# A change to a kernel

A Trainium2 kernel in raw Bass. Each change is traced through the code before it is run; then its result is given, and at the end why.

## The inputs

From the reference program:

~~~python
kernel_name = 'mk_decoder_preln_d2_seqx_r8_7e9d53'
~~~

The reference program's inputs, by name, type and shape:

~~~text
x: float32 [64, 64, 128]
ctx_1024: float32 [64, 64, 128]
L0_attn_log_Lam_real: float32 [64]
L0_attn_Lam_imag: float32 [64]
L0_attn_B_real: float32 [64, 128]
L0_attn_B_imag: float32 [64, 128]
L0_attn_C_real: float32 [128, 64]
L0_attn_C_imag: float32 [128, 64]
L0_attn_D: float32 [128]
L0_attn_log_dt: float32 [1]
L0_attn_W_out: float32 [128, 128]
L0_attn_b_out: float32 [128]
L0_ffn_centroids: float32 [8, 128]
L0_ffn_routing_bias: float32 [8]
L0_ffn_Wfc_r: float32 [8, 512, 128]
L0_ffn_Wproj_r: float32 [8, 128, 512]
L0_ffn_Wfc_sh: float32 [2, 512, 128]
L0_ffn_Wproj_sh: float32 [2, 128, 512]
L1_attn_Wq: float32 [512, 128]
L1_attn_Wk: float32 [512, 128]
L1_attn_Wv: float32 [1024, 128]
L1_attn_Wg: float32 [1024, 128]
L1_attn_Wo: float32 [128, 1024]
L1_attn_gn_weight: float32 [1024]
L1_attn_gn_bias: float32 [1024]
L1_xattn_wq: float32 [128, 128]
L1_xattn_bq: float32 [128]
L1_xattn_wk: float32 [128, 128]
L1_xattn_bk: float32 [128]
L1_xattn_wv: float32 [128, 128]
L1_xattn_bv: float32 [128]
L1_ffn_Wg: float32 [128, 8]
L1_ffn_bg: float32 [8]
L1_ffn_W1: float32 [8, 128, 512]
L1_ffn_b1: float32 [8, 512]
L1_ffn_W2: float32 [8, 512, 128]
L1_ffn_b2: float32 [8, 128]
~~~

## The kernel

This version passes the check below. Parts that the changes do not touch are left out, as marked.

~~~python
from contextlib import ExitStack
import math
import numpy as np
import concourse.bass as bass
from concourse import mybir
F32 = mybir.dt.float32
F32R = mybir.dt.float32r
I32 = mybir.dt.int32
ACT = mybir.ActivationFunctionType
ALU = mybir.AluOpType
AXIS = mybir.AxisListType
P = 128
D = 128
BATCH, SEQ = 64, 64
TOKENS = BATCH * SEQ
TILES = TOKENS // P
EPS = 1e-5
def need(eng, sem, value):
    if isinstance(value, int) and value <= 0:
        return
    eng.wait_ge(sem, value)
def skewed(eng, items, depth, step, unroll=2, peeled=1, between=None):
    for s in range(peeled * unroll):
        step(s // unroll, s % unroll)
    if between:
        between()
    with eng.Fori(peeled, items // unroll) as i:
        for k in range(unroll):
            step(i, k)
    for s in range(items, items + depth):
        step(s // unroll, s % unroll)
def live(m, items):
    return not isinstance(m, int) or 0 <= m < items
class Program:
# ... lines 35 to 40 left out
        self.X = self.sbuf("X", [P, TILES, D])
        self.stats = self.sbuf("stats", [P, TILES, 6])
        self.mean = self.sbuf("mean", [P, TILES])
        self.rstd = self.sbuf("rstd", [P, TILES])
        self.var = self.sbuf("var", [P, TILES])
        self.minus_half = self.sbuf("minus_half", [P, TILES])
        self.ident = self.sbuf("ident", [P, P])
# ... lines 48 to 53 left out
    def indirect_transfers(self, groups):
        before, self.indirect_count = self.indirect_count, self.indirect_count + 16 * TOP_K * GTILES * groups // 2
        return self.indirect_done, before
# ... lines 57 to 64 left out
            @block.sync
            def _(sp):
                for low, high in zip(starts, ends):
                    sp.sem_clear(range(low, high))
    def sbuf(self, name, shape, dt=F32, ctx=None):
        return (ctx or self.ctx).enter_context(self.nc.sbuf_tensor(name, shape, dt))
# ... lines 71 to 77 stand in the diff
        var, minus_half, now = g.var, g.minus_half, FIRST if split else TILES
        step = g.sem(f"{name}_ln_stat_step")
        var_ready = g.sem(f"{name}_ln_var_ready")
        filled = g.sem(f"{name}_ln_minus_half_filled")
        rstd_ready = g.sem(f"{name}_ln_rstd_ready")
        st = g.stats
        with nc.Block() as block:
            @block.vector
            def _(dve):
                dve.tensor_tensor(g.mean[:], st[:, :, 1], st[:, :, 4], ALU.add)
                dve.tensor_tensor(diff[:], st[:, :, 1], st[:, :, 4], ALU.subtract)
                dve.tensor_tensor(var[:], st[:, :, 2], st[:, :, 5], ALU.add).then_inc(step, 1)
                dve.wait_ge(step, 1)
                dve.tensor_scalar(g.mean[:], g.mean[:], 0.5, None, ALU.mult)
                dve.tensor_tensor(diff[:], diff[:], diff[:], ALU.mult)
                dve.tensor_scalar(var[:], var[:], 1.0 / D, EPS, ALU.mult, ALU.add).then_inc(step, 1)
                dve.wait_ge(step, 2)
                dve.scalar_tensor_tensor(out=var[:], in0=diff[:], scalar=0.25, in1=var[:],
                                         op0=ALU.mult, op1=ALU.add).then_inc(var_ready, 1)
                if vector:
                    vector(dve)
            if sync:
# ... lines 100 to 105 stand in the diff
                pool.wait_ge(filled, 1)
                pool.wait_ge(var_ready, 1)
                pool.tensor_tensor(g.rstd[:, 0:now], var[:, 0:now], minus_half[:, 0:now], ALU.pow)\
                    .then_inc(rstd_ready, 1)
def rest_of_rstd(g, pool, ready):
    pool.tensor_tensor(g.rstd[:, FIRST:TILES], g.var[:, FIRST:TILES], g.minus_half[:, FIRST:TILES], ALU.pow)\
        .then_inc(ready, 1)
GROUP = 4
GROUPS = TILES // GROUP
# ... lines 115 to 123 left out
def ssm_tables(g, t):
    nc, dram = g.nc, g.dram
    with ExitStack() as ctx:
        def sb(name, shape, dt=F32):
            return g.sbuf(f"ssm_{name}", shape, dt, ctx)
# ... lines 129 to 140 left out
        step = g.sem("ssm_table_step")
# ... lines 142 to 145 left out
        with nc.Block() as block:
            @block.sync
            def _(sp):
                def load_x():
                    for i in range(4):
                        sp.dma_start(g.X[:, 8 * i:8 * i + 8, :],
                                     dram["x"].rearrange("(i p) d -> p i d", p=P)[:, 8 * i:8 * i + 8, :])\
                            .then_inc(t["x_loaded"][i], 16)
                projection.sync(sp, load_x)
            @block.scalar
            def _(act):
# ... lines 157 to 168 left out
                for dst, src in loads:
                    act.dma_start(dst, src).then_inc(loaded, 16)
# ... lines 171 to 174 left out
                nc.scalar.activation(mag[:], lam[:], ACT.Exp, scale=-1.0).then_inc(mag_ready, 1)
# ... lines 176 to 245 left out
            def _(pe):
                def fold():
                    pe.wait_ge(loaded, 16 * 14)
                    pe.wait_ge(c_ready, 1)
                    pe.matmul(folded[0][:, 0:D], c_re_im[:], w_out[:], start=True, stop=True)
                    pe.matmul(folded[1][:, 0:D], c_im_re[:], w_out[:], start=True, stop=True).then_inc(fold_done, 1)
                projection.tensor(pe, fold)
def ssm_phase(g):
    nc = g.nc
    with ExitStack() as ctx:
        def sb(name, shape):
            return g.sbuf(f"ssm_{name}", shape, ctx=ctx)
# ... lines 258 to 264 left out
        xn = [sb(f"xn{k}", [P, GROUP, D]) for k in range(2)]
# ... lines 266 to 275 left out
        S = {k: g.sem(f"ssm_{k}") for k in names}
        batch = lambda ap: ap.rearrange("p (b t) -> p b t", t=SEQ)
        over = lambda ap: ap.unsqueeze(1).to_broadcast([P, GT // SEQ, SEQ])
        N = GROUPS
        with nc.Block() as block:
            @block.vector
            def _(dve):
                def layernorm(s):
# ... lines 284 to 290 left out
                    last.then_inc(S["xn_ready"], 1)
                layernorm(0)
                for s in range(N + 2):
# ... lines 294 to 314 left out
                    if 0 <= m < N:
                        dve.wait_ge(S["out_in_psum"], m + 1)
                        dve.wait_ge(S["bias_added"], m + 1)
                        tiles = g.X[:, GROUP * m:GROUP * m + GROUP, :]
                        dve.tensor_tensor(tiles, bank_o[m % 2][:].rearrange("p (j d) -> p j d", d=D), tiles,
                                          ALU.add).then_inc(S["x_updated"], 1)
                        dve.wait_ge(S["x_updated"], m + 1)
# ... lines 322 to 324 left out
            def _(pool):
                rest_of_rstd(g, pool, S["rstd_ready"])
                for s in range(N + 1):
# ... lines 328 to 333 left out
                    if s < N:
# ... lines 335 to 338 left out
                        pool.tensor_tensor(tiles, tiles, t["b_out"][:].unsqueeze(1).to_broadcast([P, GROUP, D]),
                                           ALU.add).then_inc(S["bias_added"], 1)
            @block.scalar
            def _(act):
                for s in range(N):
                    act.wait_ge(S["xnT_in_psum"], s + 1)
                    need(act, S["out_in_psum"], s - 2)
                    nc.scalar.activation(xnT[s % 3][:], bank_t[s % 2][:], ACT.Copy).then_inc(S["xnT_ready"], 1)
            @block.tensor
            def _(pe):
                def transpose(s):
                    pe.wait_ge(S["xn_ready"], s + 1)
                    need(pe, S["xnT_ready"], s - 1)
                    for j in range(GROUP):
                        last = pe.transpose(bank_t[s % 2][:, j * P:(j + 1) * P], xn[s % 2][:, j, :], g.ident[:])
                    last.then_inc(S["xnT_in_psum"], 1)
                transpose(0)
                for s in range(N + 2):
# ... lines 357 to 368 left out
                    if s < N:
                        pe.wait_ge(S["xnT_ready"], s + 1)
# ... lines 371 to 376 left out
HEADS, HEAD = 16, 8
QUAD = 4
QUADS = BATCH // QUAD
QKEYS = QUAD * SEQ
OCT = 8
OCTS = BATCH // OCT
OKEYS = OCT * SEQ
OTILES = OKEYS // P
class ContextProjection:
# ... lines 386 to 395 left out
    def sync(self, sp, between):
        dram = self.g.dram
        for dst, src in ((self.wk, "xa_wk"), (self.wv, "xa_wv"), (self.bk, "L1_xattn_bk")):
            sp.dma_start(dst[:], dram[src]).then_inc(self.weights, 16)
        def step(i, k):
            s = 2 * i + k
            need(sp, self.done, 2 * (s - 1))
            sp.dma_start(self.ctxT[k][:], dram["ctxT"][:, bass.ds(s * OCT, OCT), :]).then_inc(self.loaded[k], 16)
        skewed(sp, OCTS, 0, step, between=between)
    def tensor(self, pe, between):
        pe.wait_ge(self.weights, 48)
        def step(i, k):
            s = 4 * i + k
            octet, row = k // 2, k % 2 * QUAD
            pe.wait_ge(self.loaded[octet], 16 * (i + 1))
            need(pe, self.copied, s - 1)
            pe.matmul(self.bank_k[k % 2][:, 0:QKEYS], self.wk[:], self.ctxT[octet][:, row:row + QUAD, :],
                      start=True, stop=True)
            for b in range(QUAD):
                for half in range(2):
                    last = pe.matmul(self.bank_v[k % 2][64 * half:64 * half + 64, b, :],
                                     self.ctxT[octet][:, row + b, :], self.wv[:], start=True, stop=True)
            last.then_inc(self.done, 1)
        skewed(pe, QUADS, 0, step, 4, peeled=2, between=between)
    def scalar(self, act):
        act.wait_ge(self.weights, 48)
        g = self.g
        def step(i, k):
            s = 2 * i + k
            act.wait_ge(self.done, s + 1)
            g.nc.scalar.activation(g.kT[:, bass.ds(s * QKEYS, QKEYS)], self.bank_k[k][:, 0:QKEYS], ACT.Identity,
                                   bias=self.bk[:])
            g.nc.scalar.activation(g.v_twice[:, bass.ds(s * QUAD, QUAD), :], self.bank_v[k][:], ACT.Copy)\
                .then_inc(self.copied, 1)
        skewed(act, QUADS, 0, step)
def attention(g, name, projected):
    nc, dram, kT, v_twice = g.nc, g.dram, g.kT, g.v_twice
    with ExitStack() as ctx:
        def sb(n, shape):
            return g.sbuf(f"{name}_{n}", shape, ctx=ctx)
        if projected:
            wq, bq, bv = sb("wq", [D, D]), sb("bq", [D, 1]), sb("bv", [P, D])
            q = [sb(f"q{k}", [D, P]) for k in range(2)]
        else:
            v_rows = [sb(f"v_rows{k}", [P, OCT, D]) for k in range(2)]
# ... lines 441 to 460 stand in the diff
        S = {k: g.sem(f"{name}_{k}") for k in names}
        k_loaded = [g.sem(f"{name}_k_loaded{k}") for k in range(2)]
# ... lines 463 to 484 stand in the diff
                if projected:
                    for dst, src in ((wq[:], dram["xa_wq"]), (bq[:], dram["L1_xattn_bq"]),
                                     (bv[:], dram["L1_xattn_bv"].to_broadcast([P, D]))):
                        sp.dma_start(dst, src).then_inc(S["weights_loaded"], 16)
                def step(i, k):
                    j = 2 * i + k
                    if isinstance(j, int) and j == 1:
                        sp.wait_ge(S["second_cleared"], 1)
                    need(sp, S["scores_in_psum"], OTILES * (j - 1))
                    if not (isinstance(j, int) and j == 0):
                        for h in range(HEADS):
                            load_keys(sp, k, j, h)
                    if not projected:
                        need(sp, S["v_diag_ready"], j - 1)
                        for half in range(2):
                            sp.dma_start(v_rows[k][half * SEQ:(half + 1) * SEQ, :, :],
                                         dram["ctx"].rearrange("b t d -> t b d")[:, bass.ds(j * OCT, OCT), :])\
# ... lines 502 to 504 left out
            def _(pool):
                for k in range(2):
                    pool.memset(v_diag[k][:], 0.0).then_inc(S["v_cleared"], 1)
                pool.memset(ones[:], 1.0).then_inc(S["v_cleared"], 1)
                pool.wait_ge(S["v_cleared"], 3)
                for k in range(2):
                    for half in range(2):
                        pool.memset(v_diag[k][half * SEQ:(half + 1) * SEQ, :, :, half, HEAD:HEAD + 1], 1.0)\
                            .then_inc(S["ones_set"], 1)
                pool.wait_ge(S["ones_set"], 4)
                pool.memset(k_diag[1][:], 0.0).then_inc(S["second_cleared"], 1)
                pool.wait_ge(S["second_cleared"], 1)
                if projected:
                    pool.wait_ge(S["weights_loaded"], 48)
                def step(i, k):
                    j = 2 * i + k
# ... lines 521 to 528 stand in the diff
                        src = src.rearrange("p b (h c d) -> p b h c d", c=2, d=HEAD)[:, :, :, half, :]
# ... lines 530 to 567 stand in the diff
                        need(dve, S["shifted"], m - 1)
                        dve.tensor_reduce(top[b][:], bank_s[b][:], AXIS.X, ALU.max).then_inc(S["top_ready"], 1)
                        dve.wait_ge(S["top_ready"], m + 1)
                        need(dve, S["probT_in_psum"], m - 1)
                        dve.tensor_tensor(prob[b][:], bank_s[b][:],
                                          top[b][:].unsqueeze(2).to_broadcast([P, HEADS, SEQ]), ALU.subtract)\
                            .then_inc(S["shifted"], 1)
                    m = s - 5
                    if live(m, N):
                        dve.wait_ge(S["x_updated"], m + 1)
                        dve.bn_stats(g.stats[:, m, :], g.X[:, m, :])
                skewed(dve, N, 5, step, UNROLL)
            @block.scalar
# ... lines 581 to 588 stand in the diff
                        nc.scalar.activation(xnT[k % 2][:], bank_x[:, 0:P], ACT.Copy).then_inc(S["xnT_ready"], 1)
                    if projected and live(s, N):
                        act.wait_ge(S["q_in_psum"], s + 1)
                        need(act, S["scores_in_psum"], s - 1)
                        nc.scalar.activation(qT[k % 2][:], bank_x[:, P:2 * P], ACT.Identity, bias=bq[:])\
                            .then_inc(S["q_ready"], 1)
                    m = s - 2
                    if live(m, N):
                        act.wait_ge(S["probT_in_psum"], m + 1)
                        need(act, S["mixed_in_psum"], m - 1)
                        nc.scalar.activation(probT[k % 2][:], bank_t[:], ACT.Copy).then_inc(S["probT_ready"], 1)
                    m, b = s - 1, (k - 1) % 2
                    if live(m, N):
# ... lines 602 to 631 stand in the diff
                        pe.matmul(bank_x[:, P:2 * P], wq[:], xnT[k % 2][:], start=True, stop=True)\
                            .then_inc(S["q_in_psum"], 1)
                    m, b = s - 2, (k - 2) % 2
                    if live(m, N):
                        pe.wait_ge(S["exp_ready"], m + 1)
                        need(pe, S["probT_ready"], m)
                        for hp in range(HEADS // 2):
                            last = pe.transpose(bank_t[:, hp, :],
                                                prob[b][:, 2 * hp:2 * hp + 2, :].rearrange("p h t -> p (h t)"),
                                                g.ident[:])
                        last.then_inc(S["probT_in_psum"], 1)
                    m, b = s - 3, (k - 3) % 2
# ... lines 644 to 649 stand in the diff
                            for row in range(2):
                                last = pe.matmul(
                                    bank_o[64 * row:64 * row + 64, 18 * hp:18 * hp + 18],
                                    probT[b][:, hp, 64 * row:64 * row + 64],
                                    v_diag[octet][:, 2 * ((k - 3) % OTILES) + row, hp, :, :].rearrange("p c d -> p (c d)"),
                                    start=True, stop=True)
                        last.then_inc(S["mixed_in_psum"], 1)
                skewed(pe, N, 3, step, UNROLL)
R_HEADS, R_KEY, R_VAL = 8, 64, 128
def retention_tables():
    freq = 1.0 / 10000.0 ** (np.arange(0, R_KEY, 2, dtype=np.float32) / np.float32(R_KEY))
    angle = (np.arange(P) % SEQ).astype(np.float32)[:, None] * freq[None, :].astype(np.float32)
    cos, sin = np.cos(angle.astype(np.float64)), np.sin(angle.astype(np.float64))
    gamma = 1.0 - np.exp2(-5.0 - np.arange(R_HEADS))
    rel = np.arange(SEQ)[None, :] - np.arange(SEQ)[:, None]
# ... lines 665 to 668 left out
def retention_phase(g):
    nc, dram = g.nc, g.dram
    with ExitStack() as ctx:
        def sb(n, shape):
            return g.sbuf(f"ret_{n}", shape, ctx=ctx)
        def ring(n, shape, size=2):
            return [sb(f"{n}{k}", shape) for k in range(size)]
        H, HP, W = R_HEADS, R_HEADS // 2, R_HEADS * R_VAL
# ... lines 677 to 686 left out
        xn, shift = ring("xn", [P, D]), sb("shift", [P, TILES])
# ... lines 688 to 692 left out
        var, rstd = ring("var", [P, H]), ring("rstd", [P, H])
        minus_half = sb("minus_half", [P, H])
        gate, gated = ring("gate", [R_VAL, H, 2 * P]), ring("gated", [R_VAL, H, P])
        ps_qk, ps_vg, ps_t, ps_o = (ctx.enter_context(nc.psum_tensor(f"ret_ps{k}", [P, 1024], F32))
# ... lines 697 to 703 left out
        S = {k: g.sem(f"ret_{k}") for k in names}
        N, UNROLL = TILES, 4
        DVE_HEADS = H // 2
        heads = lambda ap: ap.rearrange("p (h c) -> p h c", c=R_VAL)
# ... lines 708 to 712 left out
        def load(sp):
            for dst, src in ((wv, "ret_wv"), (wqk, "ret_wqk"), (cos, "ret_cos"), (sin, "ret_sin"),
                             (decay, "ret_decay"), (wg, "ret_wg"), (wo, "ret_wo"), (gn_w, "ret_gn_w"),
                             (gn_b, "ret_gn_b")):
                sp.dma_start(dst[:], dram[src]).then_inc(S["loaded"], 16)
        row_statistics(g, "ret", load, split=True)
        with nc.Block() as block:
            @block.gpsimd
            def _(pool):
# ... lines 722 to 725 left out
                def step(i, k):
                    s = UNROLL * i + k
                    m, b = s - 2, k % 2
                    if live(m, N):
                        pool.wait_ge(S["var_ready"], m + 1)
                        need(pool, S["normed_ready"], m - 1)
                        pool.tensor_tensor(rstd[b][:], var[b][:], minus_half[:], ALU.pow).then_inc(S["rstd_ready"], 1)
                    if live(s, N):
                        pool.wait_ge(S["turned_ready"], s + 1)
                        pool.tensor_tensor(qk[k % 2][:], qk[k % 2][:], turned[k % 2][:], ALU.add)\
                            .then_inc(S["qk_ready"], 1)
                skewed(pool, N, 2, step, UNROLL)
            @block.vector
            def _(dve):
                def shifts(tiles):
                    dve.scalar_tensor_tensor(out=shift[:, tiles], in0=g.mean[:, tiles], scalar=-1.0,
                                             in1=g.rstd[:, tiles], op0=ALU.mult, op1=ALU.mult)\
                        .then_inc(S["shift_ready"], 1)
# ... lines 744 to 748 left out
                dve.tensor_reduce(wv_mean[:], wv[:], AXIS.X, ALU.add).then_inc(S["wv_step"], 1)
# ... lines 750 to 752 left out
                dve.tensor_tensor(wv[:], wv[:], wv_mean[:].unsqueeze(2).to_broadcast([D, H, R_VAL]),
                                  ALU.subtract).then_inc(S["wv_ready"], 1)
                flat_wv = wv[:].rearrange("p h c -> p (h c)")
                for low, full, high, ready in ((wqk_low[:], wqk[:], wqk_high[:], S["wqk_high_ready"]),
# ... lines 757 to 759 left out
                    dve.tensor_tensor(low, full, high, ALU.subtract).then_inc(S["w_low_ready"], 1)
                def step(i, k):
# ... lines 762 to 771 left out
                    if live(m, N):
                        dve.wait_ge(S["square_ready"], m + 1)
                        need(dve, S["rstd_ready"], m - 1)
                        dve.tensor_reduce(var[b][:], square[:], AXIS.X, ALU.add).then_inc(S["sum_ready"], 1)
# ... lines 776 to 779 left out
                    if live(m, N):
                        dve.wait_ge(S["qk_in_psum"], m + 1)
                        need(dve, S["qkT_in_psum"], m - 1)
                        src = ps_qk[:].rearrange("p (a e) -> p a e", e=R_KEY)
# ... lines 784 to 787 left out
                    if live(m, N):
                        dve.wait_ge(S["out_in_psum"], m + 1)
                        dve.tensor_tensor(g.X[:, m, :], ps_vg[:, 0:D], g.X[:, m, :], ALU.add)\
                            .then_inc(S["x_updated"], 1)
# ... lines 792 to 815 left out
                    if live(m, N):
                        dve.wait_ge(S["x_updated"], m + 1)
# ... lines 818 to 834 left out
            def _(act):
# ... lines 836 to 841 left out
                act.wait_ge(S["shift_ready"], 1)
                def step(i, k):
                    first, nearest = UNROLL * i + k, k
                    ahead, place = first - 1, (k - 1) % UNROLL
                    s, k = first - 2, (k - 2) % UNROLL
                    m = s - 2
                    if live(m, N):
                        act.wait_ge(S["mixed_in_psum"], m + 1)
                        need(act, S["sum_ready"], m)
                        nc.scalar.activation(square[:], heads(ps_o[:]), ACT.Square).then_inc(S["square_ready"], 1)
# ... lines 852 to 857 left out
                    if live(s, N):
                        act.wait_ge(S["v_in_psum"], s + 1)
                        need(act, S["mixed_in_psum"], s - 1)
                        nc.scalar.activation(v[k % 2][:], heads(ps_vg[:]), ACT.Copy).then_inc(S["v_ready"], 1)
                    m, half = s - 1, (k - 1) % 2
# ... lines 863 to 868 left out
                    if live(ahead, N):
                        act.wait_ge(S["xnT_in_psum"], ahead + 1)
# ... lines 871 to 874 left out
                    if live(first, N):
                        need(act, S["xnT_in_psum"], first - 1)
                        nc.scalar.activation(xn[nearest % 2][:], g.X[:, first, :], ACT.Identity,
                                             bias=shift[:, bass.ds(first, 1)], scale=g.rstd[:, bass.ds(first, 1)])\
                            .then_inc(S["xn_ready"], 1)
                    m = s - 2
                    if live(m, N):
                        act.wait_ge(S["normedT_in_psum"], m + 1)
                        need(act, S["out_in_psum"], m - 1)
                        for h in range(DVE_HEADS, H):
                            last = nc.scalar.activation(gated[k % 2][:, h, :].rearrange("p (r t) -> p r t", r=2),
                                                        of_head(ps_t, h), ACT.Identity,
                                                        bias=gn_b[:, h:h + 1], scale=gn_w[:, h:h + 1])
                        last.then_inc(S["affine_act"], 1)
                skewed(act, N, 4, step, UNROLL, peeled=2, between=lambda: act.wait_ge(S["shift_ready"], 2))
            @block.tensor
            def _(pe):
# ... lines 892 to 908 left out
                def step(i, k):
                    ahead, even = UNROLL * i + k, k % 2
# ... lines 911 to 931 left out
                    if live(m, N):
                        pe.wait_ge(S["gated_ready"], m + 1)
                        pe.wait_ge(S["gate_ready"], m + 2 if live(s, N) else min(m + 2, N))
                        if not live(s, N):
                            pe.wait_ge(S["x_updated"], m)
# ... lines 937 to 954 left out
                    if live(m, N):
                        if not live(s, N):
                            pe.wait_ge(S["qkT_ready"], m + 1)
                        for hp in range(HP):
                            for side, row in ((0, 0), (1, 1), (0, 1), (1, 0)):
                                dims, batch = slice(64 * side, 64 * side + 64), slice(64 * row, 64 * row + 64)
# ... lines 961 to 964 left out
                    if live(m, N):
                        if live(s, N):
                            pe.wait_ge(S["v_ready"], s + 1)
                        else:
                            pe.wait_ge(S["x_updated"], s - 2)
# ... lines 970 to 989 left out
                    if live(ahead, N):
                        pe.wait_ge(S["xn_ready"], ahead + 1)
                        need(pe, S["turned_ready"], ahead)
                        pe.transpose(ps_qk[:, 0:P], xn[even][:], g.ident[:]).then_inc(S["xnT_in_psum"], 1)
# ... lines 994 to 1003 left out
EXPERTS, FFN = 8, 512
FT = FFN // P
BIG = 1.0e38
TOP_K = 2
MOVED = 4
# ... lines 1009 to 1013 left out
def route(g, name, spec, f):
    nc, dram = g.nc, g.dram
    with ExitStack() as own:
        def sb(n, shape):
            return g.sbuf(f"{name}_{n}", shape, ctx=own)
        by_token = [P, TILES, EXPERTS]
        gate_w, gate_b = sb("gate_w", [D, EXPERTS]), sb("gate_b", [P, EXPERTS])
        rank, before, all_ones = sb("rank", [P, EXPERTS]), sb("before", [P, P]), sb("all_ones", [P, P])
        parts, N = spec["parts"], f["tiles"]
        PTILES, V = TILES // parts, parts * EXPERTS
        by_expert = [P, V, PTILES]
        tile_starts, tile_numbers = sb("tile_starts", [P, TILES]), sb("tile_numbers", [1, N])
        xn, xnT = [sb(f"xn_tile{k}", [P, D]) for k in range(4)], [sb(f"xnT{k}", [D, P]) for k in range(4)]
        zeros = sb("zeros", [P, 1024])
        logit, key, score, both = sb("logit", by_token), sb("key", by_token), sb("score", by_token), sb("both", by_token)
        first, second, place = sb("first", by_token), sb("second", by_token), sb("place", by_token)
        top, rec = sb("top", [P, TILES]), sb("rec", [P, TILES])
        ones_row, per_tile, running, over = (sb(k, by_expert) for k in ("ones_row", "per_tile", "running", "over"))
        earlier, count, tiles = sb("earlier", [P, V]), sb("count", [P, V]), sb("tiles", [P, V])
        tile_end, offset = sb("tile_end", [P, V]), sb("offset", [P, V])
        ended, owner = sb("ended", [1, N, EXPERTS]), sb("tile_owner", [1, N])
        bank_x = [own.enter_context(nc.psum_tensor(f"{name}_xT_psum{k}", [P, 512], F32)) for k in range(4)]
# ... lines 1036 to 1040 left out
        S = {k: g.sem(f"{name}_r_{k}") for k in names}
# ... lines 1042 to 1047 left out
        def load(sp):
            for dst, src in loads:
                sp.dma_start(dst, src).then_inc(S["loaded"], 16)
        row_statistics(g, name, load, split=True)
        with nc.Block() as block:
            @block.sync
            def _(sp):
                for dst, src in f["loads"]:
                    sp.dma_start(dst, src).then_inc(f["loaded"], 16)
                sp.wait_ge(S["zeros_set"], 1)
                width = zeros.shape[1]
                for slots in f["slots_x"]:
                    flat = slots.rearrange("(p a) d -> p (a d)", p=P)
                    for c in range(N * D // width):
                        sp.dma_start(flat[:, width * c:width * c + width], zeros[:]).then_inc(S["slots_zeroed"], 16)
                sp.wait_ge(S["slots_zeroed"], 16 * parts * (N * D // width))
            @block.vector
            def _(dve):
# ... lines 1066 to 1070 left out
                def xn_step(i, k):
                    s = 4 * i + k
                    if live(s, TILES):
                        need(dve, S["xnT_in_psum"], s - 3)
                        dve.tensor_scalar(xn[k][:], g.X[:, s, :], g.mean[:, bass.ds(s, 1)],
                                          g.rstd[:, bass.ds(s, 1)], ALU.subtract, ALU.mult)\
                            .then_inc(S["xn_ready"], 1)
# ... lines 1078 to 1143 left out
                for part in range(parts):
                    rows = place[:, tiles_of(part), :]
# ... lines 1146 to 1161 left out
            def _(pool):
                rest_of_rstd(g, pool, S["rstd_ready"])
                pool.memset(zeros[:], 0.0).then_inc(S["zeros_set"], 1)
                pool.memset(all_ones[:], 1.0).then_inc(S["constants_set"], 1)
                pool.memset(f["owner"][:], 0).then_inc(S["constants_set"], 1)
                pool.memset(ones_row[:], 1.0).then_inc(S["constants_set"], 1)
                pool.memset(earlier[:], 0.0).then_inc(S["constants_set"], 1)
            @block.scalar
            def _(act):
                def step(i, k):
                    s = 4 * i + k
                    act.wait_ge(S["xnT_in_psum"], s + 1)
                    need(act, S["logits_in_psum"], s - 3)
                    nc.scalar.activation(xnT[k][:], bank_x[k][:, 0:P], ACT.Copy).then_inc(S["xnT_ready"], 1)
                    if spec["shared"]:
                        nc.scalar.activation(f["xnT"][:, bass.ds(s * P, P)], bank_x[k][:, 0:P], ACT.Copy)\
                            .then_inc(S["kept"], 1)
# ... lines 1179 to 1190 left out
                def step(i, k):
                    s = 4 * i + k
                    if live(s, TILES):
                        pe.wait_ge(S["xn_ready"], s + 1)
                        need(pe, S["kept"] if spec["shared"] else S["xnT_ready"], s - 3)
                        pe.transpose(bank_x[k][:, 0:P], xn[k][:], g.ident[:]).then_inc(S["xnT_in_psum"], 1)
                    m, b = s - 2, (k - 2) % 4
                    if live(m, TILES):
                        pe.wait_ge(S["xnT_ready"], m + 1)
                        pe.matmul(bank_l[:, m, :], xnT[b][:], gate_w[:], start=True, stop=True)\
                            .then_inc(S["logits_in_psum"], 1)
# ... lines 1202 to 1206 left out
class SharedExpert:
    def __init__(self, g, name, ctx, spec, f, e):
        self.g, self.spec, self.f, self.e = g, spec, f, e
        self.hidden = [g.sbuf(f"{name}_hidden{k}", [P, FT, GT], ctx=ctx) for k in range(2)]
        self.bank_h = [ctx.enter_context(g.nc.psum_tensor(f"{name}_hidden_psum{k}", [P, GT], F32)) for k in range(4)]
        self.bank_y = [ctx.enter_context(g.nc.psum_tensor(f"{name}_y_psum{k}", [P, 4, D], F32)) for k in range(2)]
# ... lines 1213 to 1232 left out
        skewed(pe, GROUPS, 1, step, peeled=2)
    def scalar(self, act):
        def step(i, k):
            s = 2 * i + k
            for j in range(FT):
                act.wait_ge(self.up_done, FT * s + j + 1)
                need(act, self.y_in_psum, s - 1)
                self.g.nc.scalar.activation(self.hidden[k][:, j, :], self.bank_h[j][:], self.spec["gelu"])\
                    .then_inc(self.hidden_ready, 1)
        skewed(act, GROUPS, 0, step, peeled=2)
# ... lines 1243 to 1263 left out
        self.xn = [g.sbuf(f"{name}_xn{k}", [P, GTILES, D], ctx=ctx) for k in range(2)]
        self.slots_ready, self.xn_ready = g.sem(f"{name}_slots_ready"), g.sem(f"{name}_xn_ready")
        self.scattered, self.base = g.indirect_transfers(self.groups)
    def gpsimd(self, pool):
        def step(i, k):
            s = 2 * i + k
            self.turn(pool, s, (self.xn_ready, GTILES * (s + 1)), (self.slots_ready, s + 1))
            for t in range(GTILES):
                for n in range(TOP_K):
                    pool.indirect_dma_start(
                        out=self.slots[:, :],
                        out_offset=bass.IndirectOffsetOnAxis(ap=self.group_slots[k][:, n, t:t + 1], axis=0),
                        in_=self.xn[k][:, t, :], in_offset=None).then_inc(self.scattered[k], 16)
# ... lines 1277 to 1302 left out
        self.rows = [g.sbuf(f"{name}_rows{k}", [P, GTILES, TOP_K, D], ctx=ctx) for k in range(2)]
# ... lines 1304 to 1307 left out
        def step(i, k):
            s = 2 * i + k
            self.turn(pool, s, (self.added[1], GTILES * (s - 1)), (self.slots_ready, s + 1))
            for t in range(GTILES):
                for n in range(TOP_K):
                    pool.indirect_dma_start(
                        out=self.rows[k][:, t, n, :], out_offset=None, in_=self.slots[:, :],
                        in_offset=bass.IndirectOffsetOnAxis(ap=self.group_slots[k][:, n, t:t + 1], axis=0))\
                        .then_inc(self.gathered[k], 16)
# ... lines 1317 to 1324 left out
    def add(self, dve, i, k, t, n):
        tile = self.first_tile + GTILES * (2 * i + k) + t
        x = self.g.X[:, tile, :]
        dve.scalar_tensor_tensor(out=x, in0=self.rows[k][:, t, n, :], scalar=self.f[f"weight{n}"][:, bass.ds(tile, 1)],
                                 in1=x, op0=ALU.mult, op1=ALU.add).then_inc(self.added[n], 1)
# ... lines 1330 to 1352 left out
            def _(sp):
                sp.wait_ge(f["loaded"], 16 * len(f["loads"]))
            @block.gpsimd
            def _(pool):
                scatter.gpsimd(pool)
# ... lines 1358 to 1384 left out
                def _(pe):
                    pe.wait_ge(f["loaded"], 16 * len(f["loads"]))
                    shared.tensor(pe)
                @block.scalar
                def _(act):
                    shared.scalar(act)
# ... lines 1391 to 1395 left out
        _, self.held = self.g.nc.values_load_multi_w_load_instructions(
            self.f["owner"][0:1, bass.ds(self.begin + 2 * MOVED * i, LAG + 2 * MOVED)], engines=(self.kind,), min_val=0,
            max_val=EXPERTS - 1, skip_runtime_bounds_check_because="a minimum with EXPERTS - 1 bounds them")
    def of(self, place):
        return self.held[LAG + place]
def run_experts(g, name, spec, f, part, transfers=None):
    nc = g.nc
    biased, N, E0 = spec["b_up"] is not None, f["tiles"], spec["shared"]
    with ExitStack() as ctx:
        other = transfers[0](g, f"{name}_other", ctx, f, transfers[1]) if transfers else None
        def sb(n, shape):
            return g.sbuf(f"{name}_{n}", shape, ctx=ctx)
# ... lines 1408 to 1413 left out
        def ps(n, shape):
            return [ctx.enter_context(nc.psum_tensor(f"{name}_{n}_psum{k}", shape, F32)) for k in range(2)]
        bank_x, bank_h, bank_t, bank_y = ps("x", [P, 512]), ps("h", [P, FFN]), ps("hT", [P, FT, P]), ps("yt", [P, 512])
        names = ("xT_in_psum", "high_ready", "low_ready", "up_done", "biased", "hidden_ready", "hT_in_psum", "hT_ready",
                 "y_in_psum", "y_ready")
        S = {k: g.sem(f"{name}_{k}") for k in names}
# ... lines 1420 to 1424 left out
        with nc.Block() as block:
            @block.sync
            def _(sp):
                def step(i, k):
                    s = 2 * i + k
                    if live(s, N // MOVED):
                        need(sp, S["xT_in_psum"], MOVED * (s - 1))
                        sp.dma_start(x_in[k][:], tiles(f["slots_x"][part])[:, bass.ds(MOVED * s, MOVED), :])\
                            .then_inc(x_loaded[k], 16)
                    m, b = s - 3, (k - 3) % 2
                    if live(m, N // MOVED):
                        sp.wait_ge(S["y_ready"], MOVED * (m + 1))
                        sp.dma_start(tiles(f["slots_y"][part])[:, bass.ds(MOVED * m, MOVED), :], y_out[b][:])\
                            .then_inc(stored[b], 16)
# ... lines 1439 to 1443 left out
                def _(pool):
                    other.gpsimd(pool)
# ... lines 1446 to 1507 left out
            def _(dve):
                owners = Owners(g, mybir.EngineType.DVE, f, part)
                def step(i, k):
# ... lines 1511 to 1526 left out
                    if live(m, N):
# ... lines 1528 to 1530 left out
                        turn, place = (k - 3) // MOVED, (k - 3) % MOVED
# ... lines 1532 to 1548 left out
            def _(pool):
                gather.gpsimd(pool)
            if spec["last"]:
                @block.sync
                def _(sp):
                    def store(first, tiles):
                        sp.dma_start(g.out.rearrange("(i p) d -> p i d", p=P)[:, bass.ds(first, tiles), :],
                                     g.X[:, bass.ds(first, tiles), :]).then_inc(g.stored, 16)
                    store(0, gather.first_tile)
                    def step(i, k):
                        s = 2 * i + k
                        sp.wait_ge(gather.added[1], GTILES * (s + 1))
                        store(gather.first_tile + GTILES * s, GTILES)
                    skewed(sp, gather.groups, 0, step)
                    sp.wait_ge(g.stored, 16 * (1 + gather.groups))
            if shared:
                @block.tensor
                def _(pe):
                    shared.tensor(pe)
                @block.scalar
                def _(act):
                    shared.scalar(act)
# ... lines 1571 to 1701 left out
~~~

## The check

Each version is built for the chip and then run in the instruction-level simulator with its race detector on. The run must end, and the outputs must be finite and agree with the reference within bounds. A version can fail by a data race, a semaphore race, a deadlock, NaN or inf, wrong values, a read of memory that it has not written, or a refusal by the build. The simulator fills memory that was never written with NaN and refuses most reads of bytes that still belong to an earlier tile.

## Change 1, to the kernel above

~~~diff
--- before.py
+++ after.py
@@ -71,7 +71,7 @@
     def banks(self, name, ctx):
         return [ctx.enter_context(self.nc.psum_tensor(f"{name}_bank{b}", [P, 512], F32)) for b in range(8)]
 FIRST = 8
-def row_statistics(g, name, sync=None, vector=None, split=False):
+def row_statistics(g, name, sync=None, vector=None, split=False, tensor=None):
     nc = g.nc
     with ExitStack() as ctx:
         diff = g.sbuf(f"{name}_ln_diff", [P, TILES], ctx=ctx)
@@ -100,6 +100,10 @@
                 @block.sync
                 def _(sp):
                     sync(sp)
+            if tensor:
+                @block.tensor
+                def _(pe):
+                    tensor(pe)
             @block.gpsimd
             def _(pool):
                 pool.memset(minus_half[:], -0.5).then_inc(filled, 1)
@@ -441,20 +445,21 @@
         xn = [sb(f"xn{k}", [P, D]) for k in range(2)]
         xnT = [sb(f"xnT{k}", [D, P]) for k in range(2)]
         qT = q if projected else xnT
-        k_diag = [sb(f"k_diag{k}", [D, HEADS, OCT, SEQ]) for k in range(2)]
+        k_diag = [sb(f"k_diag{k}", [D, HEADS // 2, OCT, SEQ]) for k in range(2)]
         v_diag = [sb(f"v_diag{k}", [P, OCT, HEADS // 2, 2, HEAD + 1]) for k in range(2)]
         top = [sb(f"top{k}", [P, HEADS]) for k in range(2)]
         prob = [sb(f"prob{k}", [P, HEADS, SEQ]) for k in range(2)]
         probT = [sb(f"probT{k}", [P, HEADS // 2, P]) for k in range(2)]
         ones = sb("ones", [P, OCT, HEADS // 2, HEAD])
         recip = sb("recip", [P, HEADS])
-        mixed = sb("mixed", [P, HEADS, HEAD])
+        mixed = [sb(f"mixed{k}", [P, HEADS, HEAD]) for k in range(2)]
+        shift = sb("shift", [P, TILES])
         bank_s = [ctx.enter_context(nc.psum_tensor(f"{name}_scores{k}", [P, HEADS, SEQ], F32)) for k in range(2)]
         bank_t = ctx.enter_context(nc.psum_tensor(f"{name}_probT_psum", [P, HEADS // 2, P], F32))
         bank_o = ctx.enter_context(nc.psum_tensor(f"{name}_mixed_psum", [P, 512], F32))
         bank_x = ctx.enter_context(nc.psum_tensor(f"{name}_xT_psum", [P, 512], F32))
-        names = ("weights_loaded", "first_cleared", "second_cleared", "v_cleared", "ones_set", "xn_ready",
-                 "xnT_in_psum", "xnT_ready", "q_in_psum",
+        names = ("weights_loaded", "first_cleared", "second_cleared", "v_cleared", "ones_set", "shift_ready",
+                 "xn_ready", "xnT_in_psum", "xnT_ready", "q_in_psum",
                  "q_ready", "scores_in_psum", "top_ready", "shifted", "exp_ready", "probT_in_psum",
                  "probT_ready", "mixed_in_psum", "recip_ready", "mixed_ready", "x_updated", "v_diag_ready",
                  "bias_added")
@@ -463,22 +468,27 @@
         v_loaded = [g.sem(f"{name}_v_loaded{k}") for k in range(2)]
         q_ready = S["q_ready"] if projected else S["xnT_ready"]
         N, UNROLL = TILES, 2 * OTILES
-        CLEARED = 4
+        CLEARED = 2
         def load_keys(sp, k, j, h):
             rows = slice(h * HEAD, (h + 1) * HEAD)
             if projected:
                 src = kT[rows, bass.ds(j * OKEYS, OKEYS)].rearrange("p (b t) -> p b t", t=SEQ)
             else:
                 src = dram["ctxT"][rows, bass.ds(j * OCT, OCT), :]
-            sp.dma_start(k_diag[k][rows, h, :, :], src).then_inc(k_loaded[k], 16)
+            sp.dma_start(k_diag[k][rows, h % 8, :, :], src).then_inc(k_loaded[k], 16)
         def clear_first(dve):
-            for h in range(0, HEADS, CLEARED):
+            for h in range(0, HEADS // 2, CLEARED):
                 dve.memset(k_diag[0][:, h:h + CLEARED, :, :], 0.0).then_inc(S["first_cleared"], 1)
         def load_first(sp):
-            for h in range(HEADS):
+            for h in range(HEADS // 2):
                 sp.wait_ge(S["first_cleared"], h // CLEARED + 1)
                 load_keys(sp, 0, 0, h)
-        row_statistics(g, name, load_first, clear_first)
+                load_keys(sp, 0, 0, h + 8)
+        WARM = (16, 12, 8, 6, 6, 6)
+        def warm(pe, count):
+            for _ in range(count):
+                pe.transpose(bank_x[:, 2 * P:3 * P], g.ident[:], g.ident[:])
+        row_statistics(g, name, load_first, clear_first, tensor=lambda pe: warm(pe, 32))
         with nc.Block() as block:
             @block.sync
             def _(sp):
@@ -521,8 +531,6 @@
                     need(pool, S["mixed_in_psum"], OTILES * (j - 1))
                     if not projected:
                         pool.wait_ge(v_loaded[k], 32 * (i + 1))
-                    else:
-                        need(pool, S["bias_added"], OTILES * j)
                     for half in range(2):
                         rows = slice(half * SEQ, (half + 1) * SEQ)
                         src = v_twice[rows, bass.ds(j * OCT, OCT), :] if projected else v_rows[k][rows, :, :]
@@ -530,38 +538,41 @@
                         last = pool.tensor_tensor(v_diag[k][rows, :, :, half, 0:HEAD], src,
                                                   ones[rows, :, :, :], ALU.mult)
                     last.then_inc(S["v_diag_ready"], 1)
+                def add(m, b):
                     if projected:
-                        pool.wait_ge(S["v_diag_ready"], j + 1)
-                        for m in [OTILES * j + t for t in range(OTILES)]:
-                            pool.wait_ge(S["xn_ready"], m + 1)
-                            pool.tensor_tensor(g.X[:, m, :], g.X[:, m, :], bv[:], ALU.add)\
-                                .then_inc(S["bias_added"], 1)
-                skewed(pool, OCTS, 0, step)
+                        pool.wait_ge(S["xn_ready"], m + 1)
+                        pool.tensor_tensor(g.X[:, m, :], g.X[:, m, :], bv[:], ALU.add)\
+                            .then_inc(S["bias_added"], 1)
+                        pool.wait_ge(S["bias_added"], m + 1)
+                    pool.wait_ge(S["mixed_ready"], m + 1)
+                    pool.tensor_tensor(g.X[:, m, :], g.X[:, m, :], mixed[b][:].rearrange("p h c -> p (h c)"),
+                                       ALU.add).then_inc(S["x_updated"], 1)
+                for j in range(OCTS + 2):
+                    before = j - 2
+                    if live(before, OCTS):
+                        pool.wait_ge(S["v_diag_ready"], min(j, OCTS))
+                        for t in range(OTILES):
+                            add(OTILES * before + t, t % 2)
+                    if live(j, OCTS):
+                        need(pool, S["x_updated"], OTILES * (j - 1))
+                        step(j // 2, j % 2)
             @block.vector
             def _(dve):
+                dve.scalar_tensor_tensor(out=shift[:], in0=g.mean[:], scalar=-1.0, in1=g.rstd[:],
+                                         op0=ALU.mult, op1=ALU.mult).then_inc(S["shift_ready"], 1)
                 def step(i, k):
                     s = UNROLL * i + k
-                    m = s - 5
+                    m, b = s - 5, (k - 5) % 2
                     if live(m, N):
                         dve.wait_ge(S["mixed_in_psum"], m + 1)
                         need(dve, S["mixed_ready"], m)
                         out = bank_o[:, 0:HEADS * (HEAD + 1)].rearrange("p (h c) -> p h c", c=HEAD + 1)
                         dve.reciprocal(recip[:], out[:, :, HEAD]).then_inc(S["recip_ready"], 1)
                         dve.wait_ge(S["recip_ready"], m + 1)
-                        need(dve, S["x_updated"], m)
-                        dve.tensor_tensor(mixed[:], out[:, :, 0:HEAD],
+                        need(dve, S["x_updated"], m - 1)
+                        dve.tensor_tensor(mixed[b][:], out[:, :, 0:HEAD],
                                           recip[:].unsqueeze(2).to_broadcast([P, HEADS, HEAD]), ALU.mult)\
                             .then_inc(S["mixed_ready"], 1)
-                        dve.wait_ge(S["mixed_ready"], m + 1)
-                        if projected:
-                            dve.wait_ge(S["bias_added"], m + 1)
-                        dve.tensor_tensor(g.X[:, m, :], g.X[:, m, :], mixed[:].rearrange("p h c -> p (h c)"),
-                                          ALU.add).then_inc(S["x_updated"], 1)
-                    if live(s, N):
-                        need(dve, S["xnT_in_psum"], s - 1)
-                        dve.tensor_scalar(xn[k % 2][:], g.X[:, s, :], g.mean[:, bass.ds(s, 1)],
-                                          g.rstd[:, bass.ds(s, 1)], ALU.subtract, ALU.mult)\
-                            .then_inc(S["xn_ready"], 1)
                     m, b = s - 2, (k - 2) % 2
                     if live(m, N):
                         dve.wait_ge(S["scores_in_psum"], m + 1)
@@ -581,8 +592,10 @@
             def _(act):
                 if projected:
                     act.wait_ge(S["weights_loaded"], 48)
+                act.wait_ge(S["shift_ready"], 1)
                 def step(i, k):
-                    s = UNROLL * i + k
+                    ahead, place = UNROLL * i + k, k
+                    s, k = ahead - 2, (k - 2) % UNROLL
                     if live(s, N):
                         act.wait_ge(S["xnT_in_psum"], s + 1)
                         need(act, S["q_in_psum"] if projected else S["scores_in_psum"], s - 1)
@@ -602,30 +615,37 @@
                         act.wait_ge(S["shifted"], m + 1)
                         nc.scalar.activation(prob[b][:], prob[b][:], ACT.Exp, scale=1.0 / math.sqrt(HEAD))\
                             .then_inc(S["exp_ready"], 1)
-                skewed(act, N, 2, step, UNROLL)
+                    if live(ahead, N):
+                        need(act, S["xnT_in_psum"], ahead - 1)
+                        nc.scalar.activation(xn[place % 2][:], g.X[:, ahead, :], ACT.Identity,
+                                             bias=shift[:, bass.ds(ahead, 1)], scale=g.rstd[:, bass.ds(ahead, 1)])\
+                            .then_inc(S["xn_ready"], 1)
+                skewed(act, N, 4, step, UNROLL)
             @block.tensor
             def _(pe):
-                pe.wait_ge(S["ones_set"], 4)
                 if projected:
                     pe.wait_ge(S["weights_loaded"], 48)
                 def step(i, k):
                     s = UNROLL * i + k
-                    if live(s, N):
-                        pe.wait_ge(S["xn_ready"], s + 1)
-                        need(pe, q_ready, s)
-                        pe.transpose(bank_x[:, 0:P], xn[k % 2][:], g.ident[:]).then_inc(S["xnT_in_psum"], 1)
                     m, b = s - 1, (k - 1) % 2
                     if live(m, N):
                         octet = ((k - 1) // OTILES) % 2
                         pe.wait_ge(k_loaded[octet], 16 * HEADS * (i + (k - 1) // UNROLL + 1))
                         pe.wait_ge(q_ready, m + 1)
                         need(pe, S["shifted"], m - 1)
-                        for row in range(2):
-                            for half in range(2):
-                                heads = slice(8 * half, 8 * half + 8)
+                    if isinstance(s, int) and s < len(WARM):
+                        warm(pe, WARM[s])
+                    if live(s, N):
+                        pe.wait_ge(S["xn_ready"], s + 1)
+                        pe.transpose(bank_x[:, 0:P], xn[k % 2][:], g.ident[:]).then_inc(S["xnT_in_psum"], 1)
+                    if live(m, N):
+                        for half in range(2):
+                            dims, heads = slice(64 * half, 64 * half + 64), slice(8 * half, 8 * half + 8)
+                            for row in range(2):
                                 last = pe.matmul(bank_s[b][64 * row:64 * row + 64, heads, :],
-                                                 qT[b][:, 64 * row:64 * row + 64],
-                                                 k_diag[octet][:, heads, 2 * ((k - 1) % OTILES) + row, :], start=True, stop=True)
+                                                 qT[b][dims, 64 * row:64 * row + 64],
+                                                 k_diag[octet][dims, :, 2 * ((k - 1) % OTILES) + row, :],
+                                                 start=True, stop=True)
                         last.then_inc(S["scores_in_psum"], 1)
                     if projected and live(s, N):
                         pe.wait_ge(S["xnT_ready"], s + 1)
@@ -644,6 +664,8 @@
                     if live(m, N):
                         octet = ((k - 3) // OTILES) % 2
                         pe.wait_ge(S["probT_ready"], m + 1)
+                        if isinstance(m, int) and m == 0:
+                            pe.wait_ge(S["ones_set"], 4)
                         pe.wait_ge(S["v_diag_ready"], 2 * i + (k - 3) // OTILES + 1)
                         need(pe, S["mixed_ready"], m)
                         for hp in range(HEADS // 2):
~~~

### Trace

1. Hunks in order.
   - `row_statistics` gains `tensor=`, then a PE block.
   - `k_diag` shrinks from 16 to 8 head slots, `mixed` becomes two buffers, and `shift` [P, 32] and semaphore `shift_ready` are new.
   - `CLEARED` becomes 2. `load_keys` writes slot `h % 8`, `load_first` loads h and h+8, and `warm` writes `bank_x[:, 256:384]`.
   - Pool loses the grouped bias step and gains `add` and a plain loop over j.
   - DVE computes `shift` and loses xn and the X update.
   - ACT takes xn with a skew of two more steps.
   - PE moves its waits ahead of the transpose, runs warm-ups and splits the scores contraction by 64 rows. The wait on `ones_set` moves to the mix.

2. Key layout. Head h owns rows 8h..8h+7 and slot h%8. Heads 0 and 8 share slot 0, on rows 0..7 and 64..71. The scores use `dims` 0..63 for heads 0..7 and 64..127 for heads 8..15. Within each 64 rows a slot holds one head's keys and zeros, so each sum is the head's dot product. `k_diag[octet][dims, :, ...]` is 8×64 = 512 columns, and the output `heads` slice is also 512.

3. Are all the zeros written before the loads? `range(0, 8, 2)` gives 4 memsets of two slots. h=0 and h=1 wait for 1, and h=7 waits for 4, which covers slots 6 and 7. The load of h+8 follows the same wait. Sixteen DMAs still raise `k_loaded[0]` by 256, which is 16*HEADS. Buffer 1 is cleared whole by Pool, and sp waits `second_cleared` at j=1. At j=2 sp overwrites buffer 0 after scores ≥ 4, that is, after tiles 0..3.

4. Row tiles in PSUM. `bank_s[b]` is 4 KiB, two banks. Half 0 (row tile 0) writes the first bank and half 1 (row tile 64) the second. The Trainium skill's PSUM page warns that different row tiles may not write one bank together; here no score bank ever sees both. The two `row` values are column tiles on disjoint partitions. Start partitions 0 and 64 match the operands, and N=512 fits one bank.

5. Does `warm` collide with ACT reading `bank_x`? In `row_statistics` no printed engine touches PSUM, and `ident` was already used by the SSM phase. In the main loop, s=0 has no earlier reader. At s=1..5, m=s-1 is live, so `pe.wait_ge(q_ready, m + 1)` = s precedes the warm-up. ACT has then finished both `bank_x` reads of tile s-1 (`q_ready` comes after the xnT copy on ACT, or is that copy). The next ACT read needs `xnT_in_psum` s+1, raised by the transpose after the warm-up. The same page says matmuls complete in program order, so the repeated PE writes to columns 256..383 are ordered. Nothing reads those columns.

6. The removed `need(pe, q_ready, s)` guarded the overwrite of `bank_x[:, 0:P]`. `q_ready ≥ m+1` equals s, the same bound, and now stands before the transpose. The tail s=32 has no transpose and still scores tile 31.

7. xn on ACT. The first trips are ahead=0 and 1, producing xn 0 and 1 with s=-2,-1 dead. At ahead=2, s=0 copies the first transpose. xn[0] for tile 2 then needs `xnT_in_psum` ≥ 1, so transpose 0 has read that buffer. In a middle trip, ahead=12 gives s=10, k=2, probT m=8 and exp m=9; the parities agree. `skewed(act, N, 4...)` ends at ahead=35, s=33, probT m=31. The arithmetic is rstd*x - mean*rstd, with `shift` = -mean*rstd. ACT waits `shift_ready`; `[P,1]` scale and bias are legal ACTIVATE operands.

8. Is there a cycle among PE, ACT and DVE? PE step s needs xn(s), made by ACT at ahead=s, before ACT's copy of s. It needs `shifted` s-2, from DVE step s-1. That DVE step needs scores from PE step s-2, mixed tile s-6 from PE step s-3, and `probT_in_psum` s-4 (tile s-5, PE step s-3). ACT's exp of s-1 needs scores from PE step s, which precede PE's later waits on exp s-2 and probT s-3. Every dependency goes to an earlier step or an earlier line.

9. Pool order. j=0 and 1 build `v_diag` octets 0 and 1. j=2 waits `v_diag_ready` 2, adds tiles 0..3, then builds octet 2 after `x_updated` 4 and `mixed_in_psum` 4. j=3 adds 4..7 and builds octet 3. j=9 adds 28..31. PE reaching tile 8 needs `v_diag_ready` 3, which needs tiles 0..3 mixed, already possible. Does DVE's wait `x_updated` m+1 in `bn_stats` close a loop? Its tile was mixed earlier in the same DVE step. Pool reaches tile 4's add after octet 2, needing only tiles 0..3 mixed. For octet o in general, the builds before it stop at o+1 and need tiles below 4o. The loop does not close.

10. X accesses. When projected, the bias add waits `xn_ready` m+1, hence after ACT's read, and the mixed add waits `bias_added` m+1, which gives the semaphore the GPSIMD page demands between Pool instructions on shared data. When not projected, `mixed_ready` m+1 follows xn through transpose, scores, exp and mix. DVE's `bn_stats` waits `x_updated`.

11. `mixed` buffers: DVE uses (k-5)%2 = m%2 and Pool t%2 = m%2. DVE's overwrite waits `x_updated` ≥ m-1, that is, tile m-2 added. The removed DVE wait `mixed_ready` m+1 guarded only the X add, now Pool's wait. `recip` reuse keeps `need(dve, S["mixed_ready"], m)`.

12. `ones_set`: PE's first `v_diag` read is the mix of m=0, where s=3 is an integer in the peeled steps, so the wait runs. Later mixes follow it on PE, and `v_diag_ready` comes from Pool after its own `ones_set` wait.

13. Space and operands. `k_diag` frees 32 KiB against about 640 B added, and PSUM stays at 8 banks. The operands of Pool's `add`, namely `mixed`, `g.X` and `bv`, are all in SBUF. One more semaphore is made per attention; the total lies in lines left out.

14. Weighing: no fault found. The riskiest new access is `warm` in the bank ACT reads, closed by `pe.wait_ge(q_ready, m + 1)` before it and by the transpose that raises `xnT_in_psum` after it. The next is Pool's late X adds under DVE's `bn_stats` wait, closed in step 9. The version is expected to pass.

Verdict before the run: it passes the check (chance of passing: 86 in 100).

### Result

The version passed the check. It also gave the right result on a Trainium2 chip.

## Why change 1 passed

A near version failed with a data race:

~~~text
PsumBankConflict: PSUM bank conflict (core 0): Activation READ(a0_xT_psum) and the earlier PE WRITE(a0_xT_psum) both use PSUM bank 7, partitions 0-31, and nothing orders them: the earlier instruction is PE instruction #339 and engine Activation is only synchronized with PE instructions through #323.
Prior Instruction I-2077 :  PE Matmult out=[dt.float32@a0_xT_psum_set+256:[[512, 128], [1, 128]]] in=[dt.float32@ident_set:[[128, 128], [1, 128]], dt.float32@ident_set:[[128, 128], [1, 128]]] start_tensor_calc=True stop_tensor_calc=True is_transpose=True tile_size=(128, 128) tile_position=(0, 0) 
[cut]
~~~

From that version to this one:

~~~diff
--- before.py
+++ after.py
@@ -634,9 +634,9 @@
                         pe.wait_ge(q_ready, m + 1)
                         need(pe, S["shifted"], m - 1)
+                    if isinstance(s, int) and s < len(WARM):
+                        warm(pe, WARM[s])
                     if live(s, N):
                         pe.wait_ge(S["xn_ready"], s + 1)
                         pe.transpose(bank_x[:, 0:P], xn[k % 2][:], g.ident[:]).then_inc(S["xnT_in_psum"], 1)
-                    if isinstance(s, int) and s < len(WARM):
-                        warm(pe, WARM[s])
                     if live(m, N):
                         for half in range(2):
~~~

The riskiest place is `warm`, which writes `bank_x[:, 2 * P:3 * P]` in the bank from which ACT copies `bank_x[:, 0:P]`. The columns differ, but the Trainium skill's PSUM page says two engines collide by bank and quadrant, disjoint columns included. That rule, and the message's "nothing orders them", decide the case.

In the passing order `warm` stands after `pe.wait_ge(q_ready, m + 1)` and before the transpose. For s = 1 to 5 that wait shows that ACT has finished reading tile s-1. ACT's next read of the bank waits on `xnT_in_psum`, raised by the transpose issued after the warm-ups, and matmuls complete in program order. At s = 0 no earlier read exists in this block.

In the near version `warm` followed the transpose, so the transpose's increment released ACT while warm-ups could still be writing. The message names a PE write at `a0_xT_psum_set+256`, the warm-up columns, against an Activation read of bank 7, partitions 0-31. ACT is synchronized through PE #323 and the write is #339, a distance of 16, which equals `WARM[0]`. So the pair is likely the warm-ups of s = 0 and the copy of tile 0; the message does not name the loop step. The near version's effect on the chip is not run.

The trace in hindsight. The forecast was right. Step 5 decided it: it took the shared bank as the hazard, not the columns, and closed it both ways, with `q_ready` before the warm-ups and the transpose's increment after them. Step 14 named the same access as the riskiest. One reason in step 10 is overstated: the GPSIMD page asks for a wait where a different core wrote the partitions, and both of Pool's adds on `g.X[:, m, :]` start at partition 0, so the same core handles the same partitions in each; the page does not demand that wait. Step 13 left the semaphore total open because those lines are left out; the pass settles that the build accepted it. The wait cycles that steps 8 and 9 ruled out did not appear in the simulator run or on the chip.

To carry over. When filler matmuls are added in a PSUM bank that another engine reads, check that they come after the wait for that engine's last read and before the matmul whose increment releases its next read; disjoint columns do not help.
